# A change to a kernel

A Trainium2 kernel in Tile. Each change is traced through the code before it is run; then its result is given, and at the end why.

## The inputs

From the reference program:

~~~python
kernel_name = 'mk_gnn_preln_d1_gnn_r8_08bc4e'
_drawn_inputs = setup_inputs
def setup_inputs(seed: int=0):
    np.random.seed(seed)
    _w = jnp.asarray
    def _rec_inputs():
        import jax
        import jax.numpy as jnp
        _gk = jax.random.key(seed)
        x = -0.0003713 + 1 * jax.random.normal(jax.random.fold_in(_gk, 1), (12500, 128), jnp.float32)
        _s = jax.random.randint(jax.random.fold_in(_gk, 2), (200000,), 0, 12500, jnp.int32)
        _d = jax.random.randint(jax.random.fold_in(_gk, 3), (200000,), 0, 12500, jnp.int32)
        _loop = jnp.arange(12500, dtype=jnp.int32)
        src = jnp.concatenate([_s, _d, _loop])
        dst = jnp.concatenate([_d, _s, _loop])
        _o = jnp.argsort(dst, stable=True)
        src = src[_o]
        dst = dst[_o]
        edge_attr_48 = -4.21973e-05 + 0.999841 * jax.random.normal(jax.random.fold_in(_gk, 12), (412500, 48), jnp.float32)
        return (x, src, dst, edge_attr_48)
    x, src, dst, edge_attr_48 = _rec_inputs()
    def _L0_gnn_setup():
        import jax, jax.numpy as jnp
        import numpy as np
        N_NODES = 12500
        N_EDGES = 200000
        NODE_DIM = 128
        EDGE_DIM = 48
        GLOBAL_DIM = 64
        N_GRAPHS = 64
        HIDDEN = 256
        key = jax.random.key(seed)
        ks = jax.random.split(key, 9)
        nodes = jax.random.normal(ks[0], (N_NODES, NODE_DIM), dtype=jnp.float32)
        edges = jax.random.normal(ks[1], (N_EDGES, EDGE_DIM), dtype=jnp.float32)
        edge_index = jax.random.randint(ks[2], (2, N_EDGES), 0, N_NODES, dtype=jnp.int64)
        batch = jnp.sort(jax.random.randint(ks[3], (N_NODES,), 0, N_GRAPHS, dtype=jnp.int64))
        graph_globals = jax.random.normal(ks[4], (N_GRAPHS, GLOBAL_DIM), dtype=jnp.float32)
        in_dim = NODE_DIM + EDGE_DIM + GLOBAL_DIM
        s1 = 1.0 / np.sqrt(in_dim)
        s2 = 1.0 / np.sqrt(HIDDEN)
        W1 = jax.random.uniform(ks[5], (in_dim, HIDDEN), minval=-s1, maxval=s1, dtype=jnp.float32)
        b1 = jax.random.uniform(ks[6], (HIDDEN,), minval=-s1, maxval=s1, dtype=jnp.float32)
        W2 = jax.random.uniform(ks[7], (HIDDEN, NODE_DIM), minval=-s2, maxval=s2, dtype=jnp.float32)
        b2 = jax.random.uniform(ks[8], (NODE_DIM,), minval=-s2, maxval=s2, dtype=jnp.float32)
        return {'nodes': nodes, 'edges': edges, 'edge_index': edge_index, 'batch': batch, 'graph_globals': graph_globals, 'W1': W1, 'b1': b1, 'W2': W2, 'b2': b2}
    _L0_gnn_all = _L0_gnn_setup()
    _L0_gnn_in = {k: v for k, v in _L0_gnn_all.items() if k in ('graph_globals', 'W1', 'b1', 'W2', 'b2')}
    del _L0_gnn_all
    return {'x': x, 'src': src, 'dst': dst, 'edge_attr_48': edge_attr_48, 'L0_gnn_graph_globals': _L0_gnn_in['graph_globals'], 'L0_gnn_W1': _L0_gnn_in['W1'], 'L0_gnn_b1': _L0_gnn_in['b1'], 'L0_gnn_W2': _L0_gnn_in['W2'], 'L0_gnn_b2': _L0_gnn_in['b2']}
def setup_inputs(seed=0):
    import zlib
    import numpy as np
    out = dict(_drawn_inputs(seed))
    spreads = {}
    factors = {'L0_gnn_b1': 4.149}
    for name, (base, spread) in spreads.items():
        noise = np.random.default_rng([zlib.crc32(name.encode()), seed]).standard_normal(out[name].shape)
        drawn = base * np.exp(spread * noise) if base else spread * noise
        out[name] = jnp.asarray(drawn.astype(out[name].dtype))
    for name, factor in factors.items():
        out[name] = (out[name] * factor).astype(out[name].dtype)
    return out
~~~

## The kernel

This version passes the check below.

~~~python
from contextlib import ExitStack
import concourse.bass as bass
import concourse.tile as tile
from concourse import mybir
from concourse.bass import ds
from concourse.masks import make_identity
from concourse._compat import with_exitstack
F32 = mybir.dt.float32
I32 = mybir.dt.int32
AF = mybir.ActivationFunctionType
OP = mybir.AluOpType
AX = mybir.AxisListType
DVE = mybir.EngineType.DVE
P = 128
EPS = 1e-5
@with_exitstack
def kernel_body(
    ctx: ExitStack,
    tc: tile.TileContext,
    x: bass.AP,
    dst: bass.AP,
    edge_attr: bass.AP,
    graph_globals: bass.AP,
    W1: bass.AP,
    b1: bass.AP,
    W2: bass.AP,
    b2: bass.AP,
    out: bass.AP,
):
    nc = tc.nc
    N, D = x.shape
    E, DE = edge_attr.shape
    G = graph_globals.shape[1]
    H = W1.shape[1]
    T = 8
    CE = P * T
    CG = 4
    GE = CG * CE
    STEP = N * CE // E
    SL = 8
    W = 48
    WG = STEP * (CG - 1) + W
    WA = 64
    HI = 64
    K2 = HI + DE
    NCH = -(-E // CE)
    NFULL = E // CE
    TAIL = E - NFULL * CE
    NG = -(-E // GE)
    NB = -(-NCH // P)
    NH = H // P
    R = 4
    BN = R * P
    XB = 4
    EARLY = 6
    MARGIN = 64
    GSTEP = CG * STEP
    blocks = []
    n0 = 0
    if N % BN:
        assert (N % BN) % R == 0
        blocks.append((0, N % BN // R))
        n0 = N % BN
    while n0 < N:
        blocks.append((n0, P))
        n0 += BN
    supers = [[j] for j in range(len(blocks)) if blocks[j][1] < P]
    rest = [j for j in range(len(blocks)) if blocks[j][1] == P]
    supers += [rest[i:i + XB] for i in range(0, len(rest), XB)]
    ready = [min(NG - 1, -(-(a + R * m + MARGIN) // GSTEP) - 1) for a, m in blocks]
    const = ctx.enter_context(tc.tile_pool(name="const", bufs=1))
    big = ctx.enter_context(tc.tile_pool(name="big", bufs=1))
    psum = ctx.enter_context(tc.tile_pool(name="ps_agg", bufs=1, space=bass.MemoryType.PSUM))
    rel = big.tile([P, NB * P, T], F32)
    aggT = big.tile([P, N + SL + WG], F32)
    brow = const.tile([1, NB * P], F32)
    lo_i = const.tile([1, NG], I32)
    span = const.tile([P, NB, 2], F32)
    bad = const.tile([1, 1], I32)
    first = const.tile([1, NG], I32)
    with nc.allow_non_contiguous_dma(reason="a hundred numbers, once"):
        nf = E // GE
        nc.sync.dma_start(first[:, :nf], dst[:nf * GE].rearrange("(a g e) -> a g e", a=1, e=GE)[:, :, 0])
        if nf < NG:
            nc.sync.dma_start(first[:, nf:NG], dst[None, nf * GE:nf * GE + 1])
    one = const.tile([1, 1], F32)
    nc.gpsimd.memset(one, 1.0)
    steps = const.tile([1, NG, CG], F32)
    nc.gpsimd.iota(steps, pattern=[[0, NG], [STEP, CG]], base=-SL, channel_multiplier=0,
                   allow_small_or_imprecise_dtypes=True)
    least = const.tile([1, NG], F32)
    nc.gpsimd.iota(least, pattern=[[GSTEP, NG]], base=-MARGIN, channel_multiplier=0,
                   allow_small_or_imprecise_dtypes=True)
    ident = const.tile([P, P], F32)
    make_identity(nc, ident)
    iota = const.tile([P, WA], F32)
    nc.gpsimd.iota(iota, pattern=[[1, WA]], base=0, channel_multiplier=0,
                   allow_small_or_imprecise_dtypes=True)
    eps = const.tile([P, 1], F32)
    nc.gpsimd.memset(eps, EPS)
    nc.gpsimd.memset(aggT, 0.0)
    nc.gpsimd.memset(span, 0.0)
    warm = const.tile([P, 1], F32)
    nc.scalar.activation(warm, eps, AF.Sqrt, bias=eps)
    acc = []
    for i in range(3):
        ps = psum.tile([P, 512], F32, name=f"ps{i}")
        nc.vector.memset(ps, 0.0)
        acc.append(ps)
    lo_f = const.tile([1, NG], F32)
    nc.vector.tensor_scalar(lo_f, first, 0.0, float(N - 1), OP.max, OP.min)
    nc.vector.tensor_copy(lo_i, lo_f)
    nc.vector.tensor_tensor(brow[:, :NG * CG].rearrange("a (g k) -> a g k", k=CG), steps,
                            lo_f[:, :, None].to_broadcast([1, NG, CG]), OP.add)
    w1h = const.tile([D, H], F32)
    w1a = const.tile([P, H], F32)
    w1u = const.tile([G, H], F32)
    w2 = const.tile([P, NH, D], F32)
    b1_sb = const.tile([P, NH], F32)
    u = const.tile([G, 1], F32)
    b2_sb = const.tile([P, D], F32)
    bias = const.tile([P, NH], F32)
    nc.gpsimd.memset(w1a, 0.0)
    def load_weights():
        nc.scalar.dma_start(w1h, W1[0:D])
        nc.scalar.dma_start(w1a[0:DE], W1[D:D + DE])
        nc.scalar.dma_start(w1a[HI:K2], W1[D:D + DE])
        nc.scalar.dma_start(w1u, W1[D + DE:D + DE + G])
        nc.scalar.dma_start(w2, W2.rearrange("(a p) d -> p a d", p=P))
        with nc.allow_non_contiguous_dma(reason="a few hundred numbers, once"):
            nc.scalar.dma_start(b1_sb, b1.rearrange("(a p) -> p a", p=P))
            nc.scalar.dma_start(u, graph_globals[0:1].rearrange("a g -> g a"))
        nc.scalar.dma_start(b2_sb, b2[None, :].to_broadcast([P, D]))
    ep = ctx.enter_context(tc.tile_pool(name="edges", bufs=8))
    ohp = ctx.enter_context(tc.tile_pool(name="oh", bufs=3))
    def load_edges(e, c0, n):
        f = min(n, NFULL - c0)
        if f:
            nc.sync.dma_start(
                e[:, :f], edge_attr[c0 * CE:(c0 + f) * CE].rearrange("(c p t) d -> p c (t d)", p=P, t=T))
        if f < n:
            last = TAIL // T
            nc.gpsimd.memset(e[:, f], 0.0)
            nc.sync.dma_start(
                e[:last, f], edge_attr[NFULL * CE:NFULL * CE + last * T].rearrange("(p t) d -> p (t d)", t=T))
            if TAIL % T:
                nc.sync.dma_start(
                    e[last:last + 1, f, :(TAIL % T) * DE],
                    edge_attr[None, NFULL * CE + last * T:E].rearrange("a t d -> a (t d)"))
    def group(g):
        c0 = g * CG
        n = min(CG, NCH - c0)
        wg = STEP * (n - 1) + W
        e = ep.tile([P, CG, T * DE], F32, name="e")
        load_edges(e, c0, n)
        oh = ohp.tile([P, CG * T, W], F32, name="oh")
        r = rel[:, c0:c0 + n, :].rearrange("p c t -> p (c t)")
        nc.vector.tensor_tensor(
            oh[:, :n * T], iota[:, None, :W].to_broadcast([P, n * T, W]),
            r[:, :, None].to_broadcast([P, n * T, W]), OP.is_equal)
        ps = acc[g % len(acc)]
        for k in range(n):
            for t in range(T):
                h = HI * (t % 2)
                nc.tensor.matmul(
                    ps[h:h + DE, STEP * k:STEP * k + W], e[:, k, t * DE:(t + 1) * DE], oh[:, k * T + t, :],
                    start=(k == 0 and t < 2), stop=(k == n - 1 and t >= T - 2), skip_group_check=True)
        return ps, wg
    def first_node(g):
        _, at = nc.values_load_multi_w_load_instructions(
            lo_i[0:1, g:g + 1], engines=[DVE], min_val=0, max_val=N - 1,
            skip_runtime_bounds_check_because="clamped to 0..N-1 on the chip")
        return at[0]
    def add(g, ps, wg):
        at = first_node(g)
        nc.vector.tensor_tensor(aggT[:K2, ds(at, wg)], aggT[:K2, ds(at, wg)], ps[:K2, :wg], OP.add)
    with tc.tile_pool(name="dst", bufs=2) as dp, tc.tile_pool(
        name="ps_dst", bufs=2, space=bass.MemoryType.PSUM
    ) as ps_dst:
        def load_dst(b):
            rows = min(P, NCH - b * P)
            full = min(P, NFULL - b * P)
            di = dp.tile([P, CE], I32, name="di")
            if full:
                nc.sync.dma_start(
                    di[:full], dst[b * P * CE:(b * P + full) * CE].rearrange("(c e) -> c e", e=CE))
            if full < rows:
                nc.sync.dma_start(di[full:rows, :TAIL], dst[None, E - TAIL:E])
                nc.sync.dma_start(di[full:rows, TAIL:], dst[None, E - (CE - TAIL):E])
            return di, rows
        def spread(b, df, rows):
            dv = df.rearrange("c (p t) -> c t p", t=T)
            for t0 in range(0, T, 4):
                pt = ps_dst.tile([P, 4, P], F32, name="ptd")
                for t in range(4):
                    nc.tensor.transpose(pt[:, t, :rows], dv[:rows, t0 + t, :], ident[:rows, :rows])
                nc.scalar.copy(
                    rel[:, b * P:b * P + rows, t0:t0 + 4].rearrange("p c t -> p t c"),
                    pt[:, :, :rows])
        def read_dst(b):
            di, rows = load_dst(b)
            df = dp.tile([P, CE], F32, name="df")
            pb = ps_dst.tile([P, 1], F32, name="pb", bufs=1)
            nc.tensor.matmul(pb[:rows], brow[:, b * P:b * P + rows], one, start=True, stop=True)
            base = dp.tile([P, 1], F32, name="base")
            nc.vector.tensor_copy(base[:rows], pb[:rows])
            nc.vector.tensor_scalar(df[:rows], di[:rows], base[:rows], None, OP.subtract)
            spread(b, df, rows)
            nc.vector.tensor_reduce(span[:rows, b, 0:1], df[:rows], AX.X, OP.min)
            nc.vector.tensor_reduce(span[:rows, b, 1:2], df[:rows], AX.X, OP.max)
        read_dst(0)
        load_weights()
        waiting = []
        for g in range(EARLY):
            waiting.append((g, *group(g)))
            if len(waiting) > 1:
                add(*waiting.pop(0))
            if g + 1 < NB:
                read_dst(g + 1)
        for w in waiting:
            add(*w)
        worst = const.tile([P, NB, 2], F32)
        nc.vector.tensor_scalar(worst[:, :, 0], span[:, :, 0], -1.0, None, OP.mult)
        nc.vector.tensor_scalar(worst[:, :, 1], span[:, :, 1], float(1 - W), None, OP.add)
        wcol = const.tile([P, 1], F32)
        nc.vector.tensor_reduce(wcol, worst.rearrange("p b s -> p (b s)"), AX.X, OP.max)
        pw = ps_dst.tile([1, P], F32, name="pb", bufs=1)
        nc.tensor.transpose(pw, wcol, ident)
        wrow = const.tile([1, P + NG], F32)
        nc.vector.tensor_copy(wrow[:, :P], pw)
        nc.vector.tensor_tensor(wrow[:, P:], least, lo_f, OP.subtract)
        wmax = const.tile([1, 1], F32)
        nc.vector.tensor_reduce(wmax, wrow, AX.X, OP.max)
        nc.vector.tensor_scalar(bad, wmax, 0.0, 1.0, OP.max, OP.min)
        isbad = nc.values_load(bad[0:1, 0:1], min_val=0, max_val=1,
                               skip_runtime_bounds_check_because="clamped to 0..1 on the chip")
        with tc.If(isbad >= 1):
            with tc.tile_pool(name="any", bufs=1) as ap, tc.tile_pool(
                name="ps_any", bufs=1, space=bass.MemoryType.PSUM
            ) as ps_any:
                lo_row = ap.tile([1, NB * P], I32, name="lo_row")
                hi_row = ap.tile([1, NB * P], I32, name="hi_row")
                nc.gpsimd.memset(aggT, 0.0)
                for b in range(NB):
                    di, rows = load_dst(b)
                    df = dp.tile([P, CE], F32, name="df")
                    nc.vector.tensor_copy(df[:rows], di[:rows])
                    sp = ap.tile([P, 2], F32, name="sp")
                    nc.vector.tensor_reduce(sp[:rows, 0:1], df[:rows], AX.X, OP.min)
                    nc.vector.tensor_reduce(sp[:rows, 1:2], df[:rows], AX.X, OP.max)
                    nc.vector.tensor_scalar(sp[:rows], sp[:rows], 0.0, float(N - 1), OP.max, OP.min)
                    nc.vector.tensor_scalar(df[:rows], df[:rows], sp[:rows, 0:1], None, OP.subtract)
                    for s, row in ((0, lo_row), (1, hi_row)):
                        pr = ps_any.tile([1, P], F32, name="pr")
                        nc.tensor.transpose(pr[:, :rows], sp[:rows, s:s + 1], ident[:rows, :rows])
                        nc.vector.tensor_copy(row[:, b * P:b * P + rows], pr[:, :rows])
                    spread(b, df, rows)
                def windows(e_view, r_view, c):
                    lo, hi = [nc.values_load(row[0:1, c], min_val=0, max_val=N - 1,
                                             skip_runtime_bounds_check_because="clamped to 0..N-1 on the chip")
                              for row in (lo_row, hi_row)]
                    r = ap.tile([P, T], F32, name="r")
                    nc.vector.tensor_scalar(r, r_view, float(WA), None, OP.add)
                    with tc.For_i(lo, hi + 1, WA) as at:
                        at = nc.s_assert_within(at, 0, N - 1, skip_runtime_bounds_check_because="at most hi")
                        nc.vector.tensor_scalar(r, r, float(-WA), None, OP.add)
                        oh = ap.tile([P, T, WA], F32, name="oh2")
                        nc.vector.tensor_tensor(oh, iota[:, None, :].to_broadcast([P, T, WA]),
                                                r[:, :, None].to_broadcast([P, T, WA]), OP.is_equal)
                        ps = ps_any.tile([DE, WA], F32, name="ps2")
                        for t in range(T):
                            nc.tensor.matmul(ps, e_view[:, t * DE:(t + 1) * DE], oh[:, t, :],
                                             start=(t == 0), stop=(t == T - 1))
                        nc.vector.tensor_tensor(aggT[:DE, ds(at + SL, WA)], aggT[:DE, ds(at + SL, WA)], ps, OP.add)
                with tc.For_i(0, NFULL, 1) as c:
                    e = ap.tile([P, T * DE], F32, name="e2")
                    nc.sync.dma_start(e, edge_attr[ds(c * CE, CE)].rearrange("(p t) d -> p (t d)", t=T))
                    windows(e, rel[:, ds(c, 1), :].rearrange("p c t -> p (c t)"), ds(c, 1))
                if TAIL:
                    e = ap.tile([P, 1, T * DE], F32, name="e3")
                    load_edges(e, NFULL, 1)
                    windows(e[:, 0], rel[:, NFULL, :], slice(NFULL, NFULL + 1))
                nc.gpsimd.memset(rel, -1.0)
    xp = ctx.enter_context(tc.tile_pool(name="x", bufs=2))
    mp = ctx.enter_context(tc.tile_pool(name="mlp", bufs=2))
    pst = ctx.enter_context(tc.tile_pool(name="ps_t", bufs=1, space=bass.MemoryType.PSUM))
    psh = ctx.enter_context(tc.tile_pool(name="ps_h", bufs=2, space=bass.MemoryType.PSUM))
    pso = ctx.enter_context(tc.tile_pool(name="ps_o", bufs=2, space=bass.MemoryType.PSUM))
    pb = pso.tile([P, NH], F32, name="po")
    for a in range(NH):
        nc.tensor.matmul(pb[:, a:a + 1], w1u[:, a * P:(a + 1) * P], u, start=True, stop=True)
    nc.vector.tensor_tensor(bias, pb, b1_sb, OP.add)
    xs, scale, shift = {}, {}, {}
    def rows_of(ap, a, m, n):
        return ap[a:a + n * m * R].rearrange("(b p r) d -> p b (r d)", b=n, p=m)
    def load_x(s):
        js = supers[s]
        a, m = blocks[js[0]]
        xt = xp.tile([P, XB, R * D], F32, name="xt")
        k = m - m % 16
        nc.scalar.dma_start(xt[:k, :len(js)], rows_of(x, a, k, len(js)))
        if k < m:
            nc.scalar.dma_start(xt[k:m, :1], rows_of(x, a + k * R, m - k, 1))
        for i, j in enumerate(js):
            xs[j] = xt[:, i].rearrange("p (r d) -> p r d", d=D)
    def normalize(s):
        js = supers[s]
        m = blocks[js[0]][1]
        q = len(js) * R
        st = mp.tile([P, XB * R, 6], F32, name="st")
        mv = mp.tile([P, XB * R, 2], F32, name="mv")
        for i, j in enumerate(js):
            for r in range(R):
                nc.vector.bn_stats(st[:m, i * R + r, :], xs[j][:m, r, :])
                nc.vector.bn_aggr(mv[:m, i * R + r, :], st[:m, i * R + r, :])
        sc = mp.tile([P, XB * R], F32, name="sc")
        sh = mp.tile([P, XB * R], F32, name="sh")
        nc.scalar.activation(sc[:m, :q], mv[:m, :q, 1], AF.Sqrt, bias=eps[:m])
        nc.vector.reciprocal(sc[:m, :q], sc[:m, :q])
        nc.vector.scalar_tensor_tensor(sh[:m, :q], mv[:m, :q, 0], -1.0, sc[:m, :q], OP.mult, OP.mult)
        for i, j in enumerate(js):
            scale[j], shift[j] = sc[:, i * R:(i + 1) * R], sh[:, i * R:(i + 1) * R]
    def mlp(j):
        a0, m = blocks[j]
        n = R * m
        xb = mp.tile([P, R, D], F32, name="xb")
        nc.gpsimd.tensor_tensor(xb[:m], xs[j][:m], b2_sb[:m, None, :].to_broadcast([m, R, D]), OP.add)
        xn = mp.tile([P, R, D], F32, name="xn")
        pt = pst.tile([P, R, P], F32, name="pt")
        for r in range(R):
            nc.scalar.activation(xn[:m, r], xs[j][:m, r], AF.Relu,
                                 bias=shift[j][:m, r:r + 1], scale=scale[j][:m, r:r + 1])
            nc.tensor.transpose(pt[:, r, :m], xn[:m, r], ident[:m, :m])
        hT = mp.tile([P, BN], F32, name="hT")
        nc.scalar.copy(hT[:, :n].rearrange("d (p r) -> d r p", r=R), pt[:, :, :m])
        hid = mp.tile([P, NH, R, P], F32, name="hid")
        for a in range(NH):
            ph = psh.tile([P, BN], F32, name="ph")
            nc.tensor.matmul(ph[:, :n], w1h[:, a * P:(a + 1) * P], hT[:, :n], start=True, stop=False)
            nc.tensor.matmul(ph[:, :n], w1a[:K2, a * P:(a + 1) * P], aggT[:K2, SL + a0:SL + a0 + n],
                             start=False, stop=True)
            nc.scalar.activation(hid[:, a, :, :m], ph[:, :n].rearrange("h (p r) -> h r p", r=R),
                                 AF.Relu, bias=bias[:, a:a + 1])
        po = pso.tile([P, R, D], F32, name="po")
        for r in range(R):
            for a in range(NH):
                nc.tensor.matmul(po[:m, r], hid[:, a, r, :m], w2[:, a], start=(a == 0), stop=(a == NH - 1))
        ot = mp.tile([P, R, D], F32, name="ot")
        nc.vector.tensor_tensor(ot[:m], po[:m], xb[:m], OP.add)
        k = m - m % 16
        od = ot.rearrange("p r d -> p (r d)")
        nc.sync.dma_start(rows_of(out, a0, k, 1), od[:k, None, :])
        if k < m:
            nc.sync.dma_start(rows_of(out, a0 + k * R, m - k, 1), od[k:m, None, :])
    load_x(0)
    load_x(1)
    nextx, nextn, nextm = 2, 0, 0
    waiting = []
    for g in range(EARLY, NG):
        waiting.append((g, *group(g)))
        if len(waiting) > 1:
            add(*waiting.pop(0))
        if nextn < len(supers) and ready[supers[nextn][0]] <= g + 3:
            normalize(nextn)
            nextn += 1
        if nextm < len(blocks) and ready[nextm] <= g - 2:
            mlp(nextm)
            nextm += 1
            if nextx < len(supers) and nextm > supers[nextx - 2][-1]:
                load_x(nextx)
                nextx += 1
    for w in waiting:
        add(*w)
    while nextm < len(blocks):
        mlp(nextm)
        nextm += 1
_INS = ["x", "dst", "edge_attr_48", "L0_gnn_graph_globals", "L0_gnn_W1", "L0_gnn_b1", "L0_gnn_W2", "L0_gnn_b2"]
_OUTS = [((12500, 128), "float32")]
def kernel(**inputs):
    import numpy as _np
    import concourse.bacc as _bacc
    import concourse.tile as _tile
    from concourse import mybir as _mybir
    from concourse.bass_utils import run_bass_kernel_spmd as _run
    nc = _bacc.Bacc("TRN2", target_bir_lowering=False, num_devices=1)
    arrays, args = {}, []
    for name in _INS:
        a = _np.ascontiguousarray(inputs[name])
        arrays[f"in_{name}_dram"] = a
        args.append(nc.dram_tensor(f"in_{name}_dram", a.shape, _mybir.dt.from_np(a.dtype), kind="ExternalInput").ap())
    for i, (shape, dtype) in enumerate(_OUTS):
        dt = _mybir.dt.from_np(_np.dtype(dtype))
        args.append(nc.dram_tensor(f"out_{i}_dram", shape, dt, kind="ExternalOutput").ap())
    with _tile.TileContext(nc) as tc:
        kernel_body(tc, *args)
    r = _run(nc, [arrays], core_ids=[0])
    got = tuple(r.results[0][f"out_{i}_dram"] for i in range(len(_OUTS)))
    return got[0]
~~~

## The check

Each version is built for the chip and then run in the instruction-level simulator with its race detector on. The run must end, and the outputs must be finite and agree with the reference within bounds. A version can fail by a data race, a semaphore race, a deadlock, NaN or inf, wrong values, a read of memory that it has not written, or a refusal by the build. The simulator fills memory that was never written with NaN and refuses most reads of bytes that still belong to an earlier tile. Tile gives a tile its slot at its first write; tiles of one tag take their slots in the order in which the code first writes them, while other ready work may be reordered; a deadlock over slots is found when the kernel is built.

## Change 1, to the kernel above

~~~diff
--- before.py
+++ after.py
@@ -32,14 +32,16 @@
     E, DE = edge_attr.shape
     G = graph_globals.shape[1]
     H = W1.shape[1]
-    T = 8
+    T = 6
     CE = P * T
-    CG = 4
+    CG = 6
     GE = CG * CE
-    STEP = N * CE // E
-    SL = 8
-    W = 48
-    WG = STEP * (CG - 1) + W
+    SL = 6
+    W = 36
+    MID = (W - 1) / 2
+    OFF = [round(N * CE / E * (k - CG / 2)) - SL for k in range(CG)]
+    PAD = -OFF[0]
+    WG = OFF[-1] - OFF[0] + W
     WA = 64
     HI = 64
     K2 = HI + DE
@@ -52,9 +54,12 @@
     R = 4
     BN = R * P
     XB = 4
-    EARLY = 6
-    MARGIN = 64
-    GSTEP = CG * STEP
+    XBUFS = 3
+    PF = 8
+    EARLY = NB + 2
+    LAG = 2
+    GSTEP = N * GE / E
+    LEAST = int(-OFF[0] - SL - 64)
     blocks = []
     n0 = 0
     if N % BN:
@@ -67,72 +72,20 @@
     supers = [[j] for j in range(len(blocks)) if blocks[j][1] < P]
     rest = [j for j in range(len(blocks)) if blocks[j][1] == P]
     supers += [rest[i:i + XB] for i in range(0, len(rest), XB)]
-    ready = [min(NG - 1, -(-(a + R * m + MARGIN) // GSTEP) - 1) for a, m in blocks]
+    super_of = {j: s for s, js in enumerate(supers) for j in js}
+    ready = [min(NG - 1, int(-(-(a + R * m + PAD + 1 - LEAST) // GSTEP)) - 1) for a, m in blocks]
+    ctx.enter_context(tc.manual_schedule())
     const = ctx.enter_context(tc.tile_pool(name="const", bufs=1))
     big = ctx.enter_context(tc.tile_pool(name="big", bufs=1))
     psum = ctx.enter_context(tc.tile_pool(name="ps_agg", bufs=1, space=bass.MemoryType.PSUM))
+    ep = ctx.enter_context(tc.tile_pool(name="edges", bufs=PF))
+    ohp = ctx.enter_context(tc.tile_pool(name="oh", bufs=3))
     rel = big.tile([P, NB * P, T], F32)
-    aggT = big.tile([P, N + SL + WG], F32)
+    aggT = big.tile([P, N + PAD + P], F32)
     brow = const.tile([1, NB * P], F32)
     lo_i = const.tile([1, NG], I32)
-    span = const.tile([P, NB, 2], F32)
+    span = const.tile([P, NB], F32)
     bad = const.tile([1, 1], I32)
-    first = const.tile([1, NG], I32)
-    with nc.allow_non_contiguous_dma(reason="a hundred numbers, once"):
-        nf = E // GE
-        nc.sync.dma_start(first[:, :nf], dst[:nf * GE].rearrange("(a g e) -> a g e", a=1, e=GE)[:, :, 0])
-        if nf < NG:
-            nc.sync.dma_start(first[:, nf:NG], dst[None, nf * GE:nf * GE + 1])
-    one = const.tile([1, 1], F32)
-    nc.gpsimd.memset(one, 1.0)
-    steps = const.tile([1, NG, CG], F32)
-    nc.gpsimd.iota(steps, pattern=[[0, NG], [STEP, CG]], base=-SL, channel_multiplier=0,
-                   allow_small_or_imprecise_dtypes=True)
-    least = const.tile([1, NG], F32)
-    nc.gpsimd.iota(least, pattern=[[GSTEP, NG]], base=-MARGIN, channel_multiplier=0,
-                   allow_small_or_imprecise_dtypes=True)
-    ident = const.tile([P, P], F32)
-    make_identity(nc, ident)
-    iota = const.tile([P, WA], F32)
-    nc.gpsimd.iota(iota, pattern=[[1, WA]], base=0, channel_multiplier=0,
-                   allow_small_or_imprecise_dtypes=True)
-    eps = const.tile([P, 1], F32)
-    nc.gpsimd.memset(eps, EPS)
-    nc.gpsimd.memset(aggT, 0.0)
-    nc.gpsimd.memset(span, 0.0)
-    warm = const.tile([P, 1], F32)
-    nc.scalar.activation(warm, eps, AF.Sqrt, bias=eps)
-    acc = []
-    for i in range(3):
-        ps = psum.tile([P, 512], F32, name=f"ps{i}")
-        nc.vector.memset(ps, 0.0)
-        acc.append(ps)
-    lo_f = const.tile([1, NG], F32)
-    nc.vector.tensor_scalar(lo_f, first, 0.0, float(N - 1), OP.max, OP.min)
-    nc.vector.tensor_copy(lo_i, lo_f)
-    nc.vector.tensor_tensor(brow[:, :NG * CG].rearrange("a (g k) -> a g k", k=CG), steps,
-                            lo_f[:, :, None].to_broadcast([1, NG, CG]), OP.add)
-    w1h = const.tile([D, H], F32)
-    w1a = const.tile([P, H], F32)
-    w1u = const.tile([G, H], F32)
-    w2 = const.tile([P, NH, D], F32)
-    b1_sb = const.tile([P, NH], F32)
-    u = const.tile([G, 1], F32)
-    b2_sb = const.tile([P, D], F32)
-    bias = const.tile([P, NH], F32)
-    nc.gpsimd.memset(w1a, 0.0)
-    def load_weights():
-        nc.scalar.dma_start(w1h, W1[0:D])
-        nc.scalar.dma_start(w1a[0:DE], W1[D:D + DE])
-        nc.scalar.dma_start(w1a[HI:K2], W1[D:D + DE])
-        nc.scalar.dma_start(w1u, W1[D + DE:D + DE + G])
-        nc.scalar.dma_start(w2, W2.rearrange("(a p) d -> p a d", p=P))
-        with nc.allow_non_contiguous_dma(reason="a few hundred numbers, once"):
-            nc.scalar.dma_start(b1_sb, b1.rearrange("(a p) -> p a", p=P))
-            nc.scalar.dma_start(u, graph_globals[0:1].rearrange("a g -> g a"))
-        nc.scalar.dma_start(b2_sb, b2[None, :].to_broadcast([P, D]))
-    ep = ctx.enter_context(tc.tile_pool(name="edges", bufs=8))
-    ohp = ctx.enter_context(tc.tile_pool(name="oh", bufs=3))
     def load_edges(e, c0, n):
         f = min(n, NFULL - c0)
         if f:
@@ -147,100 +100,163 @@
                 nc.sync.dma_start(
                     e[last:last + 1, f, :(TAIL % T) * DE],
                     edge_attr[None, NFULL * CE + last * T:E].rearrange("a t d -> a (t d)"))
-    def group(g):
-        c0 = g * CG
-        n = min(CG, NCH - c0)
-        wg = STEP * (n - 1) + W
-        e = ep.tile([P, CG, T * DE], F32, name="e")
-        load_edges(e, c0, n)
-        oh = ohp.tile([P, CG * T, W], F32, name="oh")
-        r = rel[:, c0:c0 + n, :].rearrange("p c t -> p (c t)")
-        nc.vector.tensor_tensor(
-            oh[:, :n * T], iota[:, None, :W].to_broadcast([P, n * T, W]),
-            r[:, :, None].to_broadcast([P, n * T, W]), OP.is_equal)
-        ps = acc[g % len(acc)]
+    chunks = [min(CG, NCH - g * CG) for g in range(NG)]
+    edges, hots = {}, {}
+    def load_group(g):
+        if g < NG:
+            edges[g] = ep.tile([P, CG, T * DE], F32, name="e")
+            load_edges(edges[g], g * CG, chunks[g])
+    def onehot(g):
+        if g < NG:
+            n = chunks[g] * T
+            oh = ohp.tile([P, CG * T, W], F32, name="oh")
+            r = rel[:, g * CG:g * CG + chunks[g], :].rearrange("p c t -> p (c t)")
+            nc.vector.tensor_tensor(oh[:, :n], iota[:, None, :].to_broadcast([P, n, W]),
+                                    r[:, :, None].to_broadcast([P, n, W]), OP.is_equal)
+            hots[g] = oh
+    def contract(g):
+        n, e, oh, ps = chunks[g], edges.pop(g), hots.pop(g), acc[g % len(acc)]
         for k in range(n):
+            o = OFF[k] - OFF[0]
             for t in range(T):
                 h = HI * (t % 2)
                 nc.tensor.matmul(
-                    ps[h:h + DE, STEP * k:STEP * k + W], e[:, k, t * DE:(t + 1) * DE], oh[:, k * T + t, :],
+                    ps[h:h + DE, o:o + W], e[:, k, t * DE:(t + 1) * DE], oh[:, k * T + t, :],
                     start=(k == 0 and t < 2), stop=(k == n - 1 and t >= T - 2), skip_group_check=True)
-        return ps, wg
-    def first_node(g):
+    def add(g):
+        wg = OFF[chunks[g] - 1] - OFF[0] + W
         _, at = nc.values_load_multi_w_load_instructions(
             lo_i[0:1, g:g + 1], engines=[DVE], min_val=0, max_val=N - 1,
             skip_runtime_bounds_check_because="clamped to 0..N-1 on the chip")
-        return at[0]
-    def add(g, ps, wg):
-        at = first_node(g)
-        nc.vector.tensor_tensor(aggT[:K2, ds(at, wg)], aggT[:K2, ds(at, wg)], ps[:K2, :wg], OP.add)
-    with tc.tile_pool(name="dst", bufs=2) as dp, tc.tile_pool(
-        name="ps_dst", bufs=2, space=bass.MemoryType.PSUM
-    ) as ps_dst:
-        def load_dst(b):
-            rows = min(P, NCH - b * P)
-            full = min(P, NFULL - b * P)
-            di = dp.tile([P, CE], I32, name="di")
-            if full:
-                nc.sync.dma_start(
-                    di[:full], dst[b * P * CE:(b * P + full) * CE].rearrange("(c e) -> c e", e=CE))
-            if full < rows:
-                nc.sync.dma_start(di[full:rows, :TAIL], dst[None, E - TAIL:E])
-                nc.sync.dma_start(di[full:rows, TAIL:], dst[None, E - (CE - TAIL):E])
-            return di, rows
-        def spread(b, df, rows):
-            dv = df.rearrange("c (p t) -> c t p", t=T)
-            for t0 in range(0, T, 4):
-                pt = ps_dst.tile([P, 4, P], F32, name="ptd")
-                for t in range(4):
-                    nc.tensor.transpose(pt[:, t, :rows], dv[:rows, t0 + t, :], ident[:rows, :rows])
-                nc.scalar.copy(
-                    rel[:, b * P:b * P + rows, t0:t0 + 4].rearrange("p c t -> p t c"),
-                    pt[:, :, :rows])
-        def read_dst(b):
-            di, rows = load_dst(b)
-            df = dp.tile([P, CE], F32, name="df")
-            pb = ps_dst.tile([P, 1], F32, name="pb", bufs=1)
-            nc.tensor.matmul(pb[:rows], brow[:, b * P:b * P + rows], one, start=True, stop=True)
-            base = dp.tile([P, 1], F32, name="base")
-            nc.vector.tensor_copy(base[:rows], pb[:rows])
-            nc.vector.tensor_scalar(df[:rows], di[:rows], base[:rows], None, OP.subtract)
-            spread(b, df, rows)
-            nc.vector.tensor_reduce(span[:rows, b, 0:1], df[:rows], AX.X, OP.min)
-            nc.vector.tensor_reduce(span[:rows, b, 1:2], df[:rows], AX.X, OP.max)
-        read_dst(0)
-        load_weights()
-        waiting = []
-        for g in range(EARLY):
-            waiting.append((g, *group(g)))
-            if len(waiting) > 1:
-                add(*waiting.pop(0))
-            if g + 1 < NB:
-                read_dst(g + 1)
-        for w in waiting:
-            add(*w)
-        worst = const.tile([P, NB, 2], F32)
-        nc.vector.tensor_scalar(worst[:, :, 0], span[:, :, 0], -1.0, None, OP.mult)
-        nc.vector.tensor_scalar(worst[:, :, 1], span[:, :, 1], float(1 - W), None, OP.add)
+        to = aggT[:K2, ds(at[0], wg)]
+        nc.vector.tensor_tensor(to, to, acc[g % len(acc)][:K2, :wg], OP.add)
+    dp_ctx, ps_ctx = ExitStack(), ExitStack()
+    dp = dp_ctx.enter_context(tc.tile_pool(name="dst", bufs=2))
+    ps_dst = ps_ctx.enter_context(tc.tile_pool(name="ps_dst", bufs=2, space=bass.MemoryType.PSUM))
+    def load_dst(b):
+        rows = min(P, NCH - b * P)
+        full = min(P, NFULL - b * P)
+        di = dp.tile([P, CE], I32, name="di", bufs=3)
+        if full:
+            nc.sync.dma_start(
+                di[:full], dst[b * P * CE:(b * P + full) * CE].rearrange("(c e) -> c e", e=CE))
+        if full < rows:
+            nc.sync.dma_start(di[full:rows, :TAIL], dst[None, E - TAIL:E])
+            nc.sync.dma_start(di[full:rows, TAIL:], dst[None, E - (CE - TAIL):E])
+        return di, rows
+    def spread(b, df, rows):
+        dv = df.rearrange("c (p t) -> c t p", t=T)
+        for t0 in range(0, T, 3):
+            pt = ps_dst.tile([P, 3, P], F32, name="ptd")
+            for t in range(3):
+                nc.tensor.transpose(pt[:, t, :rows], dv[:rows, t0 + t, :], ident[:rows, :rows])
+            nc.scalar.copy(
+                rel[:, b * P:b * P + rows, t0:t0 + 3].rearrange("p c t -> p t c"),
+                pt[:, :, :rows])
+    def read_dst(b, di, rows):
+        df = dp.tile([P, CE], F32, name="df")
+        pb = ps_dst.tile([P, 1], F32, name="pb", bufs=1)
+        nc.tensor.matmul(pb[:rows], brow[:, b * P:b * P + rows], one, start=True, stop=True)
+        nc.vector.tensor_scalar(df[:rows], di[:rows], pb[:rows], None, OP.subtract)
+        spread(b, df, rows)
+        return df
+    def check_dst(b, df, rows):
+        nc.vector.tensor_reduce(span[:rows, b:b + 1], df[:rows], AX.X, OP.max, apply_absolute_value=True)
+    first = const.tile([1, NG], I32)
+    mids = [min(g * GE + GE // 2, E - 1) for g in range(NG)]
+    nf = sum(m == g * GE + GE // 2 for g, m in enumerate(mids))
+    with nc.allow_non_contiguous_dma(reason="a hundred numbers, once"):
+        h = min(nf, E // GE)
+        nc.sync.dma_start(first[:, :h], dst[:h * GE].rearrange("(a g e) -> a g e", a=1, e=GE)[:, :, GE // 2])
+        for g in range(h, NG):
+            nc.sync.dma_start(first[:, g:g + 1], dst[None, mids[g]:mids[g] + 1])
+    dis = {0: load_dst(0)}
+    load_group(0)
+    dis[1] = load_dst(1)
+    load_group(1)
+    dis[2] = load_dst(2)
+    for g in range(2, PF):
+        load_group(g)
+    one = const.tile([1, 1], F32)
+    nc.gpsimd.memset(one, 1.0)
+    steps = const.tile([1, NG, CG], F32)
+    for k in range(CG):
+        nc.gpsimd.memset(steps[:, :, k], OFF[k] + MID)
+    ident = const.tile([P, P], F32)
+    make_identity(nc, ident)
+    iota = const.tile([P, W], F32)
+    nc.gpsimd.iota(iota, pattern=[[1, W]], base=0, channel_multiplier=0,
+                   allow_small_or_imprecise_dtypes=True)
+    eps = const.tile([P, 1], F32)
+    nc.gpsimd.memset(eps, EPS)
+    zero = const.tile([P, 1], F32)
+    nc.gpsimd.memset(zero, 0.0)
+    least = const.tile([1, NG], F32)
+    nc.gpsimd.iota(least, pattern=[[1, NG]], base=0, channel_multiplier=0,
+                   allow_small_or_imprecise_dtypes=True)
+    nc.gpsimd.memset(span, 0.0)
+    lo_f = const.tile([1, NG], F32)
+    nc.vector.tensor_scalar(lo_f, first, 0.0, float(N - 1), OP.max, OP.min)
+    nc.vector.tensor_tensor(brow[:, :NG * CG].rearrange("a (g k) -> a g k", k=CG), steps,
+                            lo_f[:, :, None].to_broadcast([1, NG, CG]), OP.add)
+    nc.vector.tensor_copy(lo_i, lo_f)
+    nc.vector.tensor_scalar(iota, iota, -MID, None, OP.add)
+    df0 = read_dst(0, *dis[0])
+    acc = []
+    for i in range(3):
+        ps = psum.tile([P, 512], F32, name=f"ps{i}")
+        nc.vector.memset(ps, 0.0)
+        acc.append(ps)
+    w1h = const.tile([D, H], F32)
+    w1a = const.tile([P, H], F32)
+    w1u = const.tile([G, H], F32)
+    w2 = const.tile([P, NH, D], F32)
+    b1_sb = const.tile([P, NH], F32)
+    u = const.tile([G, 1], F32)
+    b2_sb = const.tile([P, D], F32)
+    bias = const.tile([P, NH], F32)
+    nc.vector.memset(w1a, 0.0)
+    NC = aggT.shape[1]
+    cuts = [0, 1024] + [1024 + (NC - 1024) * i // (NB - 1) for i in range(1, NB)]
+    def clear(i):
+        a, b = cuts[i], cuts[i + 1]
+        nc.scalar.copy(aggT[:, a:b], zero.to_broadcast([P, b - a]))
+    clear(0)
+    warm = const.tile([P, 1], F32)
+    nc.scalar.activation(warm, eps, AF.Sqrt, bias=eps)
+    nc.scalar.dma_start(w1h, W1[0:D])
+    nc.scalar.dma_start(w1a[0:DE], W1[D:D + DE])
+    nc.scalar.dma_start(w1a[HI:K2], W1[D:D + DE])
+    nc.scalar.dma_start(w1u, W1[D + DE:D + DE + G])
+    nc.scalar.dma_start(w2, W2.rearrange("(a p) d -> p a d", p=P))
+    with nc.allow_non_contiguous_dma(reason="a few hundred numbers, once"):
+        nc.scalar.dma_start(b1_sb, b1.rearrange("(a p) -> p a", p=P))
+        nc.scalar.dma_start(u, graph_globals[0:1].rearrange("a g -> g a"))
+    nc.scalar.dma_start(b2_sb, b2[None, :].to_broadcast([P, D]))
+    def decide():
         wcol = const.tile([P, 1], F32)
-        nc.vector.tensor_reduce(wcol, worst.rearrange("p b s -> p (b s)"), AX.X, OP.max)
+        nc.vector.tensor_reduce(wcol, span, AX.X, OP.max)
         pw = ps_dst.tile([1, P], F32, name="pb", bufs=1)
         nc.tensor.transpose(pw, wcol, ident)
         wrow = const.tile([1, P + NG], F32)
-        nc.vector.tensor_copy(wrow[:, :P], pw)
+        nc.vector.tensor_scalar(wrow[:, :P], pw, -MID, None, OP.add)
+        nc.vector.tensor_scalar(least, least, GSTEP, float(LEAST), OP.mult, OP.add)
         nc.vector.tensor_tensor(wrow[:, P:], least, lo_f, OP.subtract)
         wmax = const.tile([1, 1], F32)
         nc.vector.tensor_reduce(wmax, wrow, AX.X, OP.max)
         nc.vector.tensor_scalar(bad, wmax, 0.0, 1.0, OP.max, OP.min)
-        isbad = nc.values_load(bad[0:1, 0:1], min_val=0, max_val=1,
-                               skip_runtime_bounds_check_because="clamped to 0..1 on the chip")
+    def any_order(isbad, oh_next):
         with tc.If(isbad >= 1):
             with tc.tile_pool(name="any", bufs=1) as ap, tc.tile_pool(
                 name="ps_any", bufs=1, space=bass.MemoryType.PSUM
             ) as ps_any:
                 lo_row = ap.tile([1, NB * P], I32, name="lo_row")
                 hi_row = ap.tile([1, NB * P], I32, name="hi_row")
+                iota_a = ap.tile([P, WA], F32, name="iota_a")
+                nc.gpsimd.iota(iota_a, pattern=[[1, WA]], base=0, channel_multiplier=0,
+                               allow_small_or_imprecise_dtypes=True)
                 nc.gpsimd.memset(aggT, 0.0)
+                nc.gpsimd.memset(oh_next, 0.0)
                 for b in range(NB):
                     di, rows = load_dst(b)
                     df = dp.tile([P, CE], F32, name="df")
@@ -265,13 +281,14 @@
                         at = nc.s_assert_within(at, 0, N - 1, skip_runtime_bounds_check_because="at most hi")
                         nc.vector.tensor_scalar(r, r, float(-WA), None, OP.add)
                         oh = ap.tile([P, T, WA], F32, name="oh2")
-                        nc.vector.tensor_tensor(oh, iota[:, None, :].to_broadcast([P, T, WA]),
+                        nc.vector.tensor_tensor(oh, iota_a[:, None, :].to_broadcast([P, T, WA]),
                                                 r[:, :, None].to_broadcast([P, T, WA]), OP.is_equal)
                         ps = ps_any.tile([DE, WA], F32, name="ps2")
                         for t in range(T):
                             nc.tensor.matmul(ps, e_view[:, t * DE:(t + 1) * DE], oh[:, t, :],
                                              start=(t == 0), stop=(t == T - 1))
-                        nc.vector.tensor_tensor(aggT[:DE, ds(at + SL, WA)], aggT[:DE, ds(at + SL, WA)], ps, OP.add)
+                        to = aggT[:DE, ds(at + PAD, WA)]
+                        nc.vector.tensor_tensor(to, to, ps, OP.add)
                 with tc.For_i(0, NFULL, 1) as c:
                     e = ap.tile([P, T * DE], F32, name="e2")
                     nc.sync.dma_start(e, edge_attr[ds(c * CE, CE)].rearrange("(p t) d -> p (t d)", t=T))
@@ -280,20 +297,47 @@
                     e = ap.tile([P, 1, T * DE], F32, name="e3")
                     load_edges(e, NFULL, 1)
                     windows(e[:, 0], rel[:, NFULL, :], slice(NFULL, NFULL + 1))
-                nc.gpsimd.memset(rel, -1.0)
-    xp = ctx.enter_context(tc.tile_pool(name="x", bufs=2))
+                nc.gpsimd.memset(rel, 1000.0)
+    onehot(0)
+    dfs = {}
+    for g in range(EARLY):
+        if g + 1 < NB:
+            if g + 1 not in dis:
+                dis[g + 1] = load_dst(g + 1)
+            dfs[g + 1] = read_dst(g + 1, *dis[g + 1])
+            clear(g + 1)
+        onehot(g + 1)
+        contract(g)
+        load_group(g + PF)
+        if g:
+            add(g - 1)
+        if g == 0:
+            check_dst(0, df0, dis[0][1])
+        if g + 1 < NB:
+            check_dst(g + 1, dfs[g + 1], dis[g + 1][1])
+        if g == NB - 1:
+            decide()
+            pb = ps_dst.tile([P, NH], F32, name="pb", bufs=1)
+            for a in range(NH):
+                nc.tensor.matmul(pb[:, a:a + 1], w1u[:, a * P:(a + 1) * P], u, start=True, stop=True)
+            nc.vector.tensor_tensor(bias, pb, b1_sb, OP.add)
+    add(EARLY - 1)
+    isbad = nc.values_load(bad[0:1, 0:1], min_val=0, max_val=1,
+                           skip_runtime_bounds_check_because="clamped to 0..1 on the chip")
+    any_order(isbad, hots[EARLY])
+    ps_ctx.close()
+    dp_ctx.close()
+    xp = ctx.enter_context(tc.tile_pool(name="x", bufs=XBUFS))
     mp = ctx.enter_context(tc.tile_pool(name="mlp", bufs=2))
     pst = ctx.enter_context(tc.tile_pool(name="ps_t", bufs=1, space=bass.MemoryType.PSUM))
     psh = ctx.enter_context(tc.tile_pool(name="ps_h", bufs=2, space=bass.MemoryType.PSUM))
     pso = ctx.enter_context(tc.tile_pool(name="ps_o", bufs=2, space=bass.MemoryType.PSUM))
-    pb = pso.tile([P, NH], F32, name="po")
-    for a in range(NH):
-        nc.tensor.matmul(pb[:, a:a + 1], w1u[:, a * P:(a + 1) * P], u, start=True, stop=True)
-    nc.vector.tensor_tensor(bias, pb, b1_sb, OP.add)
-    xs, scale, shift = {}, {}, {}
+    xs, scale, shift, xns, xbs, hTs, hids, pos = {}, {}, {}, {}, {}, {}, {}, {}
     def rows_of(ap, a, m, n):
         return ap[a:a + n * m * R].rearrange("(b p r) d -> p b (r d)", b=n, p=m)
     def load_x(s):
+        if s >= len(supers):
+            return
         js = supers[s]
         a, m = blocks[js[0]]
         xt = xp.tile([P, XB, R * D], F32, name="xt")
@@ -303,77 +347,135 @@
             nc.scalar.dma_start(xt[k:m, :1], rows_of(x, a + k * R, m - k, 1))
         for i, j in enumerate(js):
             xs[j] = xt[:, i].rearrange("p (r d) -> p r d", d=D)
-    def normalize(s):
+    def statistics(s):
         js = supers[s]
         m = blocks[js[0]][1]
         q = len(js) * R
-        st = mp.tile([P, XB * R, 6], F32, name="st")
-        mv = mp.tile([P, XB * R, 2], F32, name="mv")
+        st = mp.tile([P, XB * R, 6], F32, name="st", bufs=1)
         for i, j in enumerate(js):
             for r in range(R):
                 nc.vector.bn_stats(st[:m, i * R + r, :], xs[j][:m, r, :])
-                nc.vector.bn_aggr(mv[:m, i * R + r, :], st[:m, i * R + r, :])
+        me, qe, mo, qo = [st[:m, :q, i] for i in (1, 2, 4, 5)]
+        su = mp.tile([P, XB * R], F32, name="su", bufs=1)
+        di = mp.tile([P, XB * R], F32, name="df2", bufs=1)
+        va = mp.tile([P, XB * R], F32, name="va", bufs=1)
         sc = mp.tile([P, XB * R], F32, name="sc")
         sh = mp.tile([P, XB * R], F32, name="sh")
-        nc.scalar.activation(sc[:m, :q], mv[:m, :q, 1], AF.Sqrt, bias=eps[:m])
+        nc.vector.tensor_tensor(di[:m, :q], me, mo, OP.subtract)
+        nc.vector.tensor_tensor(va[:m, :q], qe, qo, OP.add)
+        nc.vector.tensor_tensor(su[:m, :q], me, mo, OP.add)
+        nc.vector.tensor_tensor(di[:m, :q], di[:m, :q], di[:m, :q], OP.mult)
+        nc.vector.scalar_tensor_tensor(va[:m, :q], di[:m, :q], D / 4.0, va[:m, :q], OP.mult, OP.add)
+        nc.scalar.activation(sc[:m, :q], va[:m, :q], AF.Sqrt, bias=eps[:m], scale=1.0 / D)
         nc.vector.reciprocal(sc[:m, :q], sc[:m, :q])
-        nc.vector.scalar_tensor_tensor(sh[:m, :q], mv[:m, :q, 0], -1.0, sc[:m, :q], OP.mult, OP.mult)
+        nc.vector.scalar_tensor_tensor(sh[:m, :q], su[:m, :q], -0.5, sc[:m, :q], OP.mult, OP.mult)
         for i, j in enumerate(js):
             scale[j], shift[j] = sc[:, i * R:(i + 1) * R], sh[:, i * R:(i + 1) * R]
-    def mlp(j):
-        a0, m = blocks[j]
-        n = R * m
-        xb = mp.tile([P, R, D], F32, name="xb")
-        nc.gpsimd.tensor_tensor(xb[:m], xs[j][:m], b2_sb[:m, None, :].to_broadcast([m, R, D]), OP.add)
+    def normalize(j):
+        m = blocks[j][1]
         xn = mp.tile([P, R, D], F32, name="xn")
-        pt = pst.tile([P, R, P], F32, name="pt")
         for r in range(R):
             nc.scalar.activation(xn[:m, r], xs[j][:m, r], AF.Relu,
                                  bias=shift[j][:m, r:r + 1], scale=scale[j][:m, r:r + 1])
+        xb = mp.tile([P, R, D], F32, name="xb", bufs=4)
+        nc.vector.tensor_tensor(xb[:m], xs[j][:m], b2_sb[:m, None, :].to_broadcast([m, R, D]), OP.add)
+        xns[j], xbs[j] = xn, xb
+    def transpose(j):
+        m = blocks[j][1]
+        pt = pst.tile([P, R, P], F32, name="pt")
+        xn = xns.pop(j)
+        for r in range(R):
             nc.tensor.transpose(pt[:, r, :m], xn[:m, r], ident[:m, :m])
-        hT = mp.tile([P, BN], F32, name="hT")
-        nc.scalar.copy(hT[:, :n].rearrange("d (p r) -> d r p", r=R), pt[:, :, :m])
-        hid = mp.tile([P, NH, R, P], F32, name="hid")
-        for a in range(NH):
-            ph = psh.tile([P, BN], F32, name="ph")
-            nc.tensor.matmul(ph[:, :n], w1h[:, a * P:(a + 1) * P], hT[:, :n], start=True, stop=False)
-            nc.tensor.matmul(ph[:, :n], w1a[:K2, a * P:(a + 1) * P], aggT[:K2, SL + a0:SL + a0 + n],
-                             start=False, stop=True)
-            nc.scalar.activation(hid[:, a, :, :m], ph[:, :n].rearrange("h (p r) -> h r p", r=R),
-                                 AF.Relu, bias=bias[:, a:a + 1])
+        hT = mp.tile([P, P, R], F32, name="hT")
+        nc.scalar.copy(hT[:, :m], pt[:, :, :m].rearrange("d r p -> d p r"))
+        hTs[j] = hT.rearrange("d p r -> d (p r)")
+    def hidden(j, a):
+        a0, m = blocks[j]
+        n = R * m
+        if a == 0:
+            hids[j] = mp.tile([P, NH, R, P], F32, name="hid")
+        ph = psh.tile([P, BN], F32, name="ph")
+        nc.tensor.matmul(ph[:, :n], w1h[:, a * P:(a + 1) * P], hTs[j][:, :n], start=True, stop=False)
+        nc.tensor.matmul(ph[:, :n], w1a[:K2, a * P:(a + 1) * P], aggT[:K2, PAD + a0:PAD + a0 + n],
+                         start=False, stop=True)
+        nc.scalar.activation(hids[j][:, a, :, :m], ph[:, :n].rearrange("h (p r) -> h r p", r=R),
+                             AF.Relu, bias=bias[:, a:a + 1])
+    def output(j):
+        m = blocks[j][1]
         po = pso.tile([P, R, D], F32, name="po")
         for r in range(R):
             for a in range(NH):
-                nc.tensor.matmul(po[:m, r], hid[:, a, r, :m], w2[:, a], start=(a == 0), stop=(a == NH - 1))
+                nc.tensor.matmul(po[:m, r], hids[j][:, a, r, :m], w2[:, a], start=(a == 0), stop=(a == NH - 1))
+        pos[j] = po
+    def store(j):
+        a0, m = blocks[j]
         ot = mp.tile([P, R, D], F32, name="ot")
-        nc.vector.tensor_tensor(ot[:m], po[:m], xb[:m], OP.add)
+        nc.vector.tensor_tensor(ot[:m], pos.pop(j)[:m], xbs.pop(j)[:m], OP.add)
         k = m - m % 16
         od = ot.rearrange("p r d -> p (r d)")
         nc.sync.dma_start(rows_of(out, a0, k, 1), od[:k, None, :])
         if k < m:
             nc.sync.dma_start(rows_of(out, a0 + k * R, m - k, 1), od[k:m, None, :])
-    load_x(0)
-    load_x(1)
-    nextx, nextn, nextm = 2, 0, 0
-    waiting = []
-    for g in range(EARLY, NG):
-        waiting.append((g, *group(g)))
-        if len(waiting) > 1:
-            add(*waiting.pop(0))
-        if nextn < len(supers) and ready[supers[nextn][0]] <= g + 3:
-            normalize(nextn)
-            nextn += 1
-        if nextm < len(blocks) and ready[nextm] <= g - 2:
-            mlp(nextm)
-            nextm += 1
-            if nextx < len(supers) and nextm > supers[nextx - 2][-1]:
-                load_x(nextx)
-                nextx += 1
-    for w in waiting:
-        add(*w)
-    while nextm < len(blocks):
-        mlp(nextm)
-        nextm += 1
+    pieces = []
+    for j in range(len(blocks)):
+        part = blocks[j][1] / P
+        if j == 0:
+            pieces.append((0.4, 0, lambda j=j: transpose(j)))
+        pieces.append((1.8 * part, ready[j] + LAG, lambda j=j: hidden(j, 0)))
+        pieces.append((1.8 * part, ready[j] + LAG, lambda j=j: hidden(j, 1)))
+        if j + 1 < len(blocks):
+            pieces.append((0.5, 0, lambda j=j: transpose(j + 1)))
+        pieces.append((1.8 * part, ready[j] + LAG, lambda j=j: output(j)))
+    total = sum(p[0] for p in pieces)
+    rate = total / (NG - EARLY - LAG)
+    for s in range(XBUFS):
+        load_x(s)
+    seen = -1
+    prepared = 0
+    late = []
+    def prepare(upto):
+        nonlocal prepared, seen
+        while prepared <= min(upto, len(blocks) - 1):
+            s = super_of[prepared]
+            if s > seen:
+                statistics(s)
+                seen = s
+            normalize(prepared)
+            if prepared == supers[s][-1]:
+                load_x(s + XBUFS)
+            prepared += 1
+    done = 0.0
+    nextp = 0
+    prepare(0)
+    begun = -1
+    for g in range(EARLY, NG + LAG):
+        if g < NG:
+            onehot(g + 1)
+            contract(g)
+            load_group(g + PF)
+        if EARLY <= g - 1 < NG:
+            add(g - 1)
+        for j in late:
+            store(j)
+        late = []
+        budget = (g - EARLY + 1) * rate if g < NG - 1 else total
+        while nextp < len(pieces) and done < budget and (pieces[nextp][1] <= g or g >= NG):
+            cost, _, run = pieces[nextp]
+            run()
+            done += cost
+            nextp += 1
+            if len(pos):
+                late += [j for j in pos if j not in late]
+            begun = max([begun, *hTs])
+            prepare(begun + 1)
+    while nextp < len(pieces):
+        pieces[nextp][2]()
+        nextp += 1
+        for j in list(pos):
+            store(j)
+            late = [i for i in late if i != j]
+    for j in late:
+        store(j)
 _INS = ["x", "dst", "edge_attr_48", "L0_gnn_graph_globals", "L0_gnn_W1", "L0_gnn_b1", "L0_gnn_W2", "L0_gnn_b2"]
 _OUTS = [((12500, 128), "float32")]
 def kernel(**inputs):
~~~

### Trace

1. The hunks, in order.
 - Constants: T 8→6, CG 4→6, SL 6, W 36. New MID, OFF, PAD, XBUFS, PF, LAG and a float GSTEP; EARLY and WG are redefined and LEAST replaces MARGIN.
 - `tc.manual_schedule()` is entered. The ep and ohp pools open earlier, aggT becomes N+PAD+P wide, span becomes [P, NB].
 - `group` is split into `load_group`, `onehot` and `contract`.
 - `load_dst`/`spread`/`read_dst` are hoisted. di gets 3 slots, ptd becomes [P,3,P], pb is read from PSUM as a scalar, and `check_dst` takes one absolute maximum.
 - `first` now reads group middles. aggT is cleared by ScalarE in pieces; weight loads are inlined.
 - The fallback gains `iota_a`, a clear of `oh_next`, offset PAD and `memset(rel, 1000.0)`.
 - The bias matmuls move to tag pb. bn_aggr is replaced by arithmetic. The MLP becomes pieces with budget pacing.

2. Numbers. CE = 768, GE = 4608, NFULL = 537, TAIL = 84, NCH = 538, NG = 90, NB = 5, EARLY = 7. N*CE/E = 23.27, so OFF = [-76,-53,-29,-6,17,41], PAD = 76, WG = 153. aggT has 12704 columns. The largest add ends at 12499+153 = 12652, inside. brow uses 540 of 640 columns, and 538 are read.

3. Window mapping. `steps` holds OFF[k]+MID and iota is shifted by -17.5, so a match at w means node = lo+OFF[k]+w. The matmul writes ps column OFF[k]+76+w and the add goes to column lo onward, so the column is node+76. `aggT[:K2, PAD + a0:...]` reads that. Half-integers near 12500 are exact in fp32. Closed.

4. PSUM accumulation. Windows start at 0, 23, 47, 70, 93, 117 with width 36, so columns 0..152 are all written. `start` is set at k=0 for t=0 (partitions 0-47) and t=1 (64-111). The Trainium skill's PSUM page states that the clear covers the bank in the written quadrants only, so the two halves do not clear each other and later k overwrite or add per column. Rows 48-63 hold the memset zero. The last group has n=4 and wg=129, all written.

5. Does the check word stay 0? Ordinary chunk: at k=0 edges begin near lo-70 and the window begins at lo-76. Six nodes of slack against a drift of about 1.4 nodes is adequate. The tail differs. `di[full:rows, TAIL:]` takes `dst[None, E - (CE - TAIL):E]`, which is 684 edges, reaching back about 20.7 nodes to roughly 12479. Chunk 537 is g=89, k=3. mids[89] = 412416 = E-84, so lo is near 12497 and the base is 12497-6+17.5 = 12508.5. The lowest df is about -29.5. `check_dst` covers rows=26, this row included, so 29.5-17.5 = 12 is positive and `bad` is 1. With T=8 the pad was only 172 edges and stayed inside the window. So the `any_order` branch is taken on these inputs. This costs time; whether it costs correctness needs a trace.

6. Fallback values. aggT is zeroed after adds 0..6. Each block is reread, sp takes min and max, df becomes relative to min, `spread` rewrites rel. `windows` compares r with the zero-based `iota_a`, not the shifted iota, and adds at `at + PAD`, the right column. The last column is at most 12499+76+64 = 12639. Only rows 0-47 receive sums; the others remain zero. The tail's e3 is memset whole and 14 rows (84/6) are loaded, with TAIL%T = 0; pad edges add zero.

7. Is anything double counted afterwards? Group 7's one-hot was already built by `onehot(g + 1)` at g=6; `nc.gpsimd.memset(oh_next, 0.0)` clears hots[7]. Later one-hots see rel=1000, outside ±17.5, hence zero. All adds from group 7 on add zero. The branch yields the full sums once. Unwritten reads: lo_row and hi_row are written to 537 and read to 537, rel likewise.

8. Banks. acc 3 + ptd 2 + pb 1 + pr 1 + ps2 1 = 8. After the close: acc 3 + pt 1 + ph 2 + po 2 = 8. ps_ctx closes before dp_ctx, last in first out.

9. aggT 50816 + rel 15360 + const about 12832 + edges 55296 + oh 15552 = 149856. x 24576 and mlp about 29500 give about 203,900 of about 212,800. Fits.

10. Slots under in-order scheduling. di: 0,1,2 loaded; the fourth, at g=2, follows `read_dst(0)`. df: two slots, and `read_dst(2)` at g=1 follows `check_dst(0)` at g=0. e: eight loaded, and `load_group(8)` follows `contract(0)`. oh has at most two live. No later-in-program release is required.

11. MLP slots. There are 25 blocks; total cost 144.2 over 81 steps gives 1.78 per group. Early: g=7 runs transpose(0) and both hidden(0); g=8 transpose(1), output(0), hidden(1,0); g=9 stores 0. Middle: blocks are gated about 3.67 groups apart, so a burst holds one output. xb then holds j, j+1, j+2, three of four; po at most one or two. Last: block 24 has ready 89, runs at g=90 after `add(89)`, and is stored at g=91. xt slot s is reloaded only after its last `normalize`.

12. Is a block read before its sums are complete? ready solves GSTEP*g' + 6 >= end+77 for the first later group, and pieces run from ready+2, after add(ready+1). Here the fallback had already summed everything. Closed.

13. Operands and initialization. `tensor_scalar(df, di, pb)` has one SBUF tensor and a PSUM pointer scalar; the skill's PSUM page says pointer scalars do not count toward the limit of one PSUM tensor input. The cuts 0, 1024, 3944, 6864, 9784, 12704 are cleared by clear(0)..clear(4), before any add that touches them. w1a rows 48-63 come from the memset.

14. Statistics. Fields 1, 2, 4, 5 are taken as mean and summed square deviation of two halves; va = qe+qo+32*(difference)², divided by 128, is the variance if that layout holds. The Trainium skill does not say what bn_stats writes, so some risk stays.

15. Weighing. The one surprise is the tail pad, which certainly sends the run into the branch of nested dynamic loops: 537 outer trips, most with one inner trip. Its arithmetic closes, so the cost is time, with some residual risk of a timeout or a loop-related hazard. The riskiest new access is group 7's prebuilt one-hot crossing the branch, closed by `nc.gpsimd.memset(oh_next, 0.0)`. The forecast is a pass, with a slow run.

Verdict before the run: it passes the check (chance of passing: 66 in 100).

### Result

The version passed the check. It also gave the right result on a Trainium2 chip.

## Why change 1 passed

A near version deadlocked:

~~~text
DeadlockException: Deadlock detected!
Tile xb_1038 (needed by I-1039, InstTensorTensor from kernel.py::381) is waiting for a slot of tag 'xb' (without tag= or offset=, a tile's tag is its name) of pool 'mlp' (bufs=2); all of that tag's slots are held by xb_885, xb_971.
If the tiles on a line above must be live at the same time, raise bufs= for their tag or give some of them another tag.
  line 496, in kernel: with _tile.TileContext(nc) as tc:
~~~

From that version to this one:

~~~diff
--- before.py
+++ after.py
@@ -378,5 +378,5 @@
             nc.scalar.activation(xn[:m, r], xs[j][:m, r], AF.Relu,
                                  bias=shift[j][:m, r:r + 1], scale=scale[j][:m, r:r + 1])
-        xb = mp.tile([P, R, D], F32, name="xb")
+        xb = mp.tile([P, R, D], F32, name="xb", bufs=4)
         nc.vector.tensor_tensor(xb[:m], xs[j][:m], b2_sb[:m, None, :].to_broadcast([m, R, D]), OP.add)
         xns[j], xbs[j] = xn, xb
~~~

In `normalize`, `xb` lives until `store` reads it, and `prepare(begun + 1)` runs ahead of that store. At g=7 `transpose(0)` runs, and block 1 gets its `xb`. At g=8 `transpose(1)` sets `begun` to 1, so `prepare(2)` writes a third `xb`, before `output(0)` runs; `store(0)` comes only at g=9.

With the pool's `bufs=2` this is the reported deadlock: `xb_1038` waits while `xb_885` and `xb_971` hold both slots. They are likely blocks 2, 0 and 1. The only line that differs is `bufs=4` on `xb`.

The rule, from the message and the code's order, is that under manual order, when those writes and that read are on one engine, a tag needs as many slots as its tiles that must be live at the same time: here, the tiles written before the first one's last reader. The budget and the `ready[j] + LAG` gate keep this at three: gates are about 3.67 groups apart, and reaching a fourth `xb` needs `output(j)`, both `hidden(j+1)` and `transpose(j+2)` before the next trip's stores. So four slots leave one spare.

By the code, the tail padding also sends this run through `any_order`; which branch ran is not printed. There `oh_next` is cleared to zero and `rel` is set to 1000.0, outside the window, so later groups add zero.

The trace in hindsight. Step 11 decided it: its "xb then holds j, j+1, j+2, three of four" is the count that the near version breaks with two slots.

One false step: step 4 says the last group "has n=4 and wg=129". `OFF[chunks[g] - 1]` is OFF[3] = -6, so wg is -6+76+36 = 106; all 106 columns are still written.

The result settles step 14's doubt over the `bn_stats` fields, which rested on an assumed layout, and step 15's residual risk of a timeout. It does not show which branch was taken.

To carry over. When a change splits a loop body into pieces under manual order, count for each tag the tiles that must be live at the same time, as here those first written before the oldest one's last read, and compare that count with the tag's `bufs`.
